# Node phase: four-deep input buffers, split x and table loads, and a staggered block loop unrolled by four

A Trainium2 kernel in raw Bass, reviewed for correctness before it was run.

## The reference

~~~python
import numpy as np
import jax
import jax.numpy as jnp
def _softmax(x, axis=-1):
    return jax.nn.softmax(x, axis=axis)
def _gelu(x):
    return jax.nn.gelu(x, approximate=True)
def _silu(x):
    return jax.nn.silu(x)
def _sigmoid(x):
    return jax.nn.sigmoid(x)
def _layernorm(x, axis=-1, eps=1e-05):
    m = jnp.mean(x, axis=axis, keepdims=True)
    v = jnp.var(x, axis=axis, keepdims=True)
    return (x - m) / jnp.sqrt(v + eps)
def _scatter_add(tgt, idx, src, axis=0):
    return tgt.at[idx].add(src)
def _segment_sum(src, seg, n):
    return jax.ops.segment_sum(src, seg, n)
kernel_name = 'mk_gnn_resnorm_d1_gnn_r32_52b116'
def setup_inputs(seed: int=0):
    np.random.seed(seed)
    _w = jnp.asarray
    def _rec_inputs():
        import jax
        import jax.numpy as jnp
        _gk = jax.random.key(seed)
        x = -0.000202 + 1 * jax.random.normal(jax.random.fold_in(_gk, 1), (50000, 128), jnp.float32)
        src = jax.random.randint(jax.random.fold_in(_gk, 2), (50000,), 0, 50000, jnp.int32)
        dst = jax.random.randint(jax.random.fold_in(_gk, 3), (50000,), 0, 50000, jnp.int32)
        _o = jnp.argsort(dst, stable=True)
        src = src[_o]
        dst = dst[_o]
        edge_attr_16 = 0.000254156 + 0.999948 * jax.random.normal(jax.random.fold_in(_gk, 11), (50000, 16), jnp.float32)
        return (x, src, dst, edge_attr_16)
    x, src, dst, edge_attr_16 = _rec_inputs()
    def _L0_gnn_setup():
        import jax, jax.numpy as jnp
        import numpy as np
        N = 50000
        E = 25000
        D = 128
        DE = 16
        key = jax.random.key(seed)
        ks = jax.random.split(key, 12)
        def lin(k, fan_in, fan_out):
            bound = 1.0 / np.sqrt(fan_in)
            kw, kb = jax.random.split(k)
            W = jax.random.uniform(kw, (fan_in, fan_out), jnp.float32, -bound, bound)
            b = jax.random.uniform(kb, (fan_out,), jnp.float32, -bound, bound)
            return (W, b)
        x = jax.random.normal(ks[0], (N, D), jnp.float32)
        edge_index = jax.random.randint(ks[1], (2, E), 0, N, jnp.int64)
        edge_attr = jax.random.normal(ks[2], (E, DE), jnp.float32)
        eW1, eb1 = lin(ks[3], 2 * D + DE, D)
        eW2, eb2 = lin(ks[4], D, D)
        nW1, nb1 = lin(ks[5], 2 * D, D)
        nW2, nb2 = lin(ks[6], D, D)
        return {'x': x, 'edge_index': edge_index, 'edge_attr': edge_attr, 'eW1': eW1, 'eb1': eb1, 'eW2': eW2, 'eb2': eb2, 'nW1': nW1, 'nb1': nb1, 'nW2': nW2, 'nb2': nb2}
    _L0_gnn_all = _L0_gnn_setup()
    _L0_gnn_in = {k: v for k, v in _L0_gnn_all.items() if k in ('eW1', 'eb1', 'eW2', 'eb2', 'nW1', 'nb1', 'nW2', 'nb2')}
    del _L0_gnn_all
    return {'x': x, 'src': src, 'dst': dst, 'edge_attr_16': edge_attr_16, 'L0_gnn_eW1': _L0_gnn_in['eW1'], 'L0_gnn_eb1': _L0_gnn_in['eb1'], 'L0_gnn_eW2': _L0_gnn_in['eW2'], 'L0_gnn_eb2': _L0_gnn_in['eb2'], 'L0_gnn_nW1': _L0_gnn_in['nW1'], 'L0_gnn_nb1': _L0_gnn_in['nb1'], 'L0_gnn_nW2': _L0_gnn_in['nW2'], 'L0_gnn_nb2': _L0_gnn_in['nb2']}
def reference(x, src, dst, edge_attr_16, L0_gnn_eW1, L0_gnn_eb1, L0_gnn_eW2, L0_gnn_eb2, L0_gnn_nW1, L0_gnn_nb1, L0_gnn_nW2, L0_gnn_nb2):
    import jax
    import jax.numpy as jnp
    def _L0_gnn_ref(x, edge_index, edge_attr, eW1, eb1, eW2, eb2, nW1, nb1, nW2, nb2):
        import jax, jax.numpy as jnp
        import numpy as np
        N = 50000
        E = 25000
        D = 128
        DE = 16
        row, col = (edge_index[0], edge_index[1])
        edge_input = jnp.concatenate([x[row], x[col], edge_attr], axis=-1)
        h = jax.nn.silu(edge_input @ eW1 + eb1)
        m_ij = jax.nn.silu(h @ eW2 + eb2)
        agg = jax.ops.segment_sum(m_ij, row, num_segments=x.shape[0])
        node_input = jnp.concatenate([x, agg], axis=-1)
        update = jax.nn.silu(node_input @ nW1 + nb1) @ nW2 + nb2
        return x + update
    edge_index = jnp.stack([src, dst])
    x = _layernorm(x + _L0_gnn_ref(x, edge_index, edge_attr_16, L0_gnn_eW1, L0_gnn_eb1, L0_gnn_eW2, L0_gnn_eb2, L0_gnn_nW1, L0_gnn_nb1, L0_gnn_nW2, L0_gnn_nb2), axis=-1)
    return x
_drawn_inputs = setup_inputs
def setup_inputs(seed=0):
    import zlib
    import numpy as np
    out = dict(_drawn_inputs(seed))
    spreads = {}
    factors = {'edge_attr_16': 8.0,
     'L0_gnn_eW1': 8.0,
     'L0_gnn_eb1': 23.045,
     'L0_gnn_eW2': 7.953,
     'L0_gnn_eb2': 54.405,
     'L0_gnn_nb1': 8.0,
     'L0_gnn_nb2': 3.605}
    for name, (base, spread) in spreads.items():
        noise = np.random.default_rng([zlib.crc32(name.encode()), seed]).standard_normal(out[name].shape)
        drawn = base * np.exp(spread * noise) if base else spread * noise
        out[name] = jnp.asarray(drawn.astype(out[name].dtype))
    for name, factor in factors.items():
        out[name] = (out[name] * factor).astype(out[name].dtype)
    return out
~~~

## The kernel before

This version passed the check below.

~~~python
from contextlib import ExitStack
import concourse.bass as bass
from concourse import mybir
P = 128
D = 128
TILES = 4
GROUP = TILES * P
ROWS = 8
BLOCK = ROWS * P
EPS = 1e-5
F32 = mybir.dt.float32
I32 = mybir.dt.int32
ALU = mybir.AluOpType
ACT = mybir.ActivationFunctionType
def edge_split(E):
    full = E // GROUP
    rest = E - full * GROUP
    return full, TILES - 1, rest // (TILES - 1)
def node_split(N):
    full = N // BLOCK
    rest = N - full * BLOCK
    return full, [(P, 4), ((rest - 4 * P) // 3, 3)]
def gnn_kernel(nc, x, xT, src, gather_idx, attrT, w1s, w1d, w1a, eb1, w2, eb2, nw1a, nb1, nw1b, nw2, nb2, out):
    N = x.shape[0]
    E = src.shape[0]
    DE = attrT.shape[0]
    FULL, LAST_TILES, LAST_P = edge_split(E)
    GROUPS = FULL + 1
    BLOCKS, ENDS = node_split(N)
    SCATTERED_ALL = 16 * (FULL * TILES + LAST_TILES)
    assert FULL % 2 == 1 and BLOCKS % 2 == 0
    assert FULL * GROUP + LAST_TILES * LAST_P == E
    assert BLOCKS * BLOCK + sum(p * r for p, r in ENDS) == N
    table = nc.dram_tensor("table", (N + GROUP, D), F32, kind="Internal").ap()
    with ExitStack() as ctx:
        def sb(name, shape, dt=F32):
            return ctx.enter_context(nc.sbuf_tensor(name, shape, dt))
        def sem(name):
            return ctx.enter_context(nc.semaphore(name))
        psum = [ctx.enter_context(nc.psum_tensor(f"psum{i}", [P, BLOCK], F32)) for i in range(4)]
        w_src, w_dst, w_e2, w_self, w_agg, w_out = (
            sb(n, [P, D]) for n in ("w_src", "w_dst", "w_e2", "w_self", "w_agg", "w_out"))
        w_attr = sb("w_attr", [DE, D])
        b_e1, b_e2 = sb("b_e1", [P, 1]), sb("b_e2", [P, 1])
        b_n1, b_n2 = sb("b_n1", [P, D]), sb("b_n2", [P, D])
        half_n2 = sb("half_n2", [P, D])
        zero = sb("zero", [P, TILES * D])
        ones = sb("ones", [P, P])
        gate_in, gate = sb("gate_in", [1, 1]), sb("gate", [1, 1])
        ident = sb("ident", [P, P])
        earlier = sb("earlier", [P, 2 * P])
        waste_i = sb("waste_i", [P, TILES], I32)
        waste = sb("waste", [P, TILES])
        minus_half = sb("minus_half", [P, ROWS])
        xT_in = [sb(f"xT_in{s}", [P, BLOCK]) for s in range(2)]
        t_new = [sb(f"t_new{s}", [P, BLOCK]) for s in range(2)]
        gidx = [sb(f"gidx{s}", [P, 2 * TILES], I32) for s in range(2)]
        x_src = [sb(f"x_src{s}", [P, TILES * D]) for s in range(2)]
        x_dst = [sb(f"x_dst{s}", [P, TILES * D]) for s in range(2)]
        src_row = [sb(f"src_row{s}", [P, GROUP], I32) for s in range(2)]
        src_col = [sb(f"src_col{s}", [P, TILES], I32) for s in range(2)]
        attr = [sb(f"attr{s}", [DE, GROUP]) for s in range(2)]
        src_f = [sb(f"src_f{s}", [P, TILES]) for s in range(2)]
        xsT = [sb(f"xsT{s}", [P, GROUP]) for s in range(2)]
        xdT = [sb(f"xdT{s}", [P, GROUP]) for s in range(2)]
        hT = [sb(f"hT{s}", [P, GROUP]) for s in range(2)]
        mT = [sb(f"mT{s}", [P, GROUP]) for s in range(2)]
        q = [sb(f"q{s}", [P, GROUP]) for s in range(2)]
        q_sum = [sb(f"q_sum{s}", [P, GROUP]) for s in range(2)]
        same = [sb(f"same{s}", [P, TILES // 2, 3 * P]) for s in range(2)]
        junk = sb("junk", [P, TILES, 2 * P])
        repeats = [sb(f"repeats{s}", [P, TILES]) for s in range(2)]
        to_waste = [sb(f"to_waste{s}", [P, TILES]) for s in range(2)]
        put_off = [sb(f"put_off{s}", [P, TILES]) for s in range(2)]
        sidx = [sb(f"sidx{s}", [P, TILES], I32) for s in range(2)]
        t_in = [sb(f"t_in{s}", [P, BLOCK]) for s in range(2)]
        x_in = [sb(f"x_in{s}", [P, BLOCK]) for s in range(2)]
        uT = [sb(f"uT{s}", [P, BLOCK]) for s in range(2)]
        base = [sb(f"base{s}", [P, BLOCK]) for s in range(2)]
        y = [sb(f"y{s}", [P, BLOCK]) for s in range(2)]
        y_out = [sb(f"y_out{s}", [P, BLOCK]) for s in range(2)]
        stats = [sb(f"stats{s}", [P, ROWS, 6]) for s in range(2)]
        moments = [sb(f"moments{s}", [P, ROWS, 2]) for s in range(2)]
        var_eps = [sb(f"var_eps{s}", [P, ROWS]) for s in range(2)]
        rstd = [sb(f"rstd{s}", [P, ROWS]) for s in range(2)]
        shift = [sb(f"shift{s}", [P, ROWS]) for s in range(2)]
        s_weights = sem("s_weights")
        s_zero, s_ones, s_consts, s_waste_i, s_waste = (
            sem("s_zero"), sem("s_ones"), sem("s_consts"), sem("s_waste_i"), sem("s_waste"))
        s_half_n2, s_gate_in, s_gate = sem("s_half_n2"), sem("s_gate_in"), sem("s_gate")
        s_waste_rows = sem("s_waste_rows")
        s_xT_in = [sem(f"s_xT_in{s}") for s in range(2)]
        s_table_mm, s_t_new = sem("s_table_mm"), sem("s_t_new")
        s_t_stored = [sem(f"s_t_stored{s}") for s in range(2)]
        s_gidx = [sem(f"s_gidx{s}") for s in range(2)]
        s_edge_in = [sem(f"s_edge_in{s}") for s in range(2)]
        s_gathered = [sem(f"s_gathered{s}") for s in range(2)]
        s_src_turned, s_dst_turned = sem("s_src_turned"), sem("s_dst_turned")
        s_xsT, s_xdT = sem("s_xsT"), sem("s_xdT")
        s_h_mm, s_hT, s_m_mm, s_mT = sem("s_h_mm"), sem("s_hT"), sem("s_m_mm"), sem("s_mT")
        s_q_mm, s_q, s_sum_mm, s_q_sum = sem("s_q_mm"), sem("s_q"), sem("s_sum_mm"), sem("s_q_sum")
        s_src_f, s_same, s_repeats, s_put_off, s_sidx = (
            sem("s_src_f"), sem("s_same"), sem("s_repeats"), sem("s_put_off"), sem("s_sidx"))
        s_scattered = sem("s_scattered")
        s_node_in = [sem(f"s_node_in{s}") for s in range(2)]
        s_t_turned, s_uT, s_upd_mm, s_base, s_y = sem("s_t_turned"), sem("s_uT"), sem("s_upd_mm"), sem("s_base"), sem("s_y")
        s_stats, s_moments, s_var_eps, s_rstd, s_y_out = (
            sem("s_stats"), sem("s_moments"), sem("s_var_eps"), sem("s_rstd"), sem("s_y_out"))
        s_shift, s_y_out_act = sem("s_shift"), sem("s_y_out_act")
        s_out = [sem(f"s_out{s}") for s in range(2)]
        WEIGHT_LOADS = 11
        def dve_rows(r):
            return (3 * r) // 8
        def wait(eng, s, value):
            if not isinstance(value, int) or value > 0:
                eng.wait_ge(s, value)
        def blocks(eng, step):
            def at(b, half, s, shape=(P, ROWS), n0=None):
                step(b, half, s, *shape, b * BLOCK if n0 is None else n0)
            for b in range(2):
                at(b, 0, b)
            with eng.Fori(1, BLOCKS // 2) as k:
                for s in range(2):
                    at(k * 2 + s, k, s)
            n0 = BLOCKS * BLOCK
            for b, shape in enumerate(ENDS, BLOCKS):
                at(b, b // 2, b % 2, shape, n0)
                n0 += shape[0] * shape[1]
        def blocks_staggered(eng, first, second):
            def shape(b):
                return (*ENDS[b - BLOCKS], BLOCKS * BLOCK + sum(p * r for p, r in ENDS[:b - BLOCKS])) \
                    if isinstance(b, int) and b >= BLOCKS else (P, ROWS, b * BLOCK)
            def step(b, half, s):
                if not isinstance(b, int) or b + 1 < BLOCKS + len(ENDS):
                    first(b + 1, half + s, 1 - s, *shape(b + 1))
                second(b, half, s, *shape(b))
            first(0, 0, 0, *shape(0))
            for b in range(2):
                step(b, 0, b)
            with eng.Fori(1, BLOCKS // 2 - 1) as k:
                for s in range(2):
                    step(k * 2 + s, k, s)
            for b in range(BLOCKS - 2, BLOCKS + len(ENDS)):
                step(b, b // 2, b % 2)
        def groups(eng, step):
            for g in range(2):
                step(g, 0, g)
            with eng.Fori(1, FULL // 2 - 1) as k:
                for s in range(2):
                    step(k * 2 + s, k, s)
            for g in range(FULL - 3, GROUPS):
                step(g, g // 2, g % 2)
        def shape_of(g):
            return (LAST_TILES, LAST_P) if isinstance(g, int) and g == FULL else (TILES, P)
        def pairs_of(tiles):
            return [[t for t in (a, a + 1) if t < tiles] for a in range(0, tiles, 2)]
        def rows_of(ap, n0, p, r):
            return ap[bass.ds(n0, p * r), :].rearrange("(p r) d -> p (r d)", p=p)
        def mm_view(g_psum):
            return g_psum[:, 0:GROUP], g_psum[:, GROUP:2 * GROUP]
        p_src, p_dst = mm_view(psum[0])
        p_h, p_m = mm_view(psum[1])
        p_q, p_sum = mm_view(psum[2])
        block = ctx.enter_context(nc.Block())
        @block.sync
        def _(sp):
            for dst_sb, src_dram in ((w_self, nw1a), (w_src, w1s), (w_dst, w1d), (w_attr, w1a), (w_e2, w2),
                                     (w_agg, nw1b), (w_out, nw2)):
                sp.dma_start(dst_sb[:], src_dram).then_inc(s_weights, 16)
            for dst_sb, src_dram in ((b_e1, eb1), (b_e2, eb2)):
                sp.dma_start(dst_sb[:], src_dram.rearrange("(p a) -> p a", a=1)).then_inc(s_weights, 16)
            for dst_sb, src_dram in ((b_n1, nb1), (b_n2, nb2)):
                sp.dma_start(dst_sb[:], src_dram.partition_broadcast(P)).then_inc(s_weights, 16)
            sp.wait_ge(s_zero, 1)
            sp.dma_start(rows_of(table, N, P, TILES), zero[:]).then_inc(s_waste_rows, 16)
            def load_gidx(g, half, s):
                wait(sp, s_gathered[s], half * (2 * TILES * 16))
                sp.dma_start(gidx[s][:], gather_idx[g]).then_inc(s_gidx[s], 16)
            load_gidx(0, 0, 0)
            load_gidx(1, 0, 1)
            def load_xT(b, half, s, p, r, n0):
                wait(sp, s_table_mm, b - 1)
                sp.dma_start(xT_in[s][:, 0:p * r], xT[:, bass.ds(n0, p * r)]).then_inc(s_xT_in[s], 16)
            blocks(sp, load_xT)
            def load_edges(g, half, s):
                tiles, p = shape_of(g)
                n = tiles * p
                wait(sp, s_h_mm, g - 1)
                wait(sp, s_sidx, g - 1)
                e0 = g * GROUP
                sp.dma_start(attr[s][:, 0:n], attrT[:, bass.ds(e0, n)]).then_inc(s_edge_in[s], 16)
                sp.dma_start(src_row[s][:, 0:n], src[bass.ds(e0, n)].partition_broadcast(P)).then_inc(s_edge_in[s], 16)
                sp.dma_start(src_col[s][:], gather_idx[g][:, 0:TILES]).then_inc(s_edge_in[s], 16)
                if not isinstance(g, int) or g + 2 < GROUPS:
                    load_gidx(g + 2, half + 1, s)
            groups(sp, load_edges)
            sp.wait_ge(s_scattered, SCATTERED_ALL)
            def load_nodes(b, half, s, p, r, n0):
                wait(sp, s_t_turned, b - 1)
                wait(sp, s_base, b - 1)
                sp.dma_start(t_in[s][0:p, 0:r * D], rows_of(table, n0, p, r)).then_inc(s_node_in[s], 16)
                sp.dma_start(x_in[s][0:p, 0:r * D], rows_of(x, n0, p, r)).then_inc(s_node_in[s], 16)
            blocks(sp, load_nodes)
            ends = BLOCKS + len(ENDS)
            for s in range(2):
                sp.wait_ge(s_out[s], 16 * ((ends - s + 1) // 2))
        @block.gpsimd
        def _(pool):
            pool.memset(zero[:], 0.0).then_inc(s_zero, 1)
            pool.memset(ones[:], 1.0).then_inc(s_ones, 1)
            pool.memset(earlier[:, 0:P], 1.0).then_inc(s_consts, 1)
            pool.memset(minus_half[:], -0.5).then_inc(s_consts, 1)
            pool.memset(gate_in[:], 0.0).then_inc(s_gate_in, 1)
            pool.iota(waste_i[:], [[P, TILES]], base=N, channel_multiplier=1).then_inc(s_waste_i, 1)
            pool.wait_ge(s_zero, 1)
            pool.wait_ge(s_ones, 1)
            pool.affine_select(out=ident[:], in_=zero[:, 0:P], compare_op=ALU.not_equal, fill=1.0, base=0,
                               pattern=[[-1, P]], channel_multiplier=1).then_inc(s_consts, 1)
            pool.affine_select(out=earlier[:, P:2 * P], in_=ones[:], compare_op=ALU.is_gt, fill=0.0, base=0,
                               pattern=[[-1, P]], channel_multiplier=1).then_inc(s_consts, 1)
            def gather(g, half, s, some):
                tiles, p = shape_of(g)
                for t in some:
                    if t >= tiles:
                        continue
                    for rows, col in ((x_src[s], t), (x_dst[s], TILES + t)):
                        pool.indirect_dma_start(
                            rows[0:p, t * D:(t + 1) * D], None, x[:, :],
                            bass.IndirectOffsetOnAxis(ap=gidx[s][0:p, col:col + 1], axis=0),
                        ).then_inc(s_gathered[s], 16)
            def gather_wait(g, half, s):
                wait(pool, s_gidx[s], (half + 1) * 16)
                wait(pool, s_src_turned, g - 1)
                wait(pool, s_dst_turned, g - 1)
            for g in range(2):
                gather_wait(g, 0, g)
                gather(g, 0, g, range(TILES))
            def table_ready():
                for s in range(2):
                    pool.wait_ge(s_t_stored[s], 16 * (BLOCKS // 2 + 1))
                pool.wait_ge(s_waste_rows, 16)
                pool.wait_ge(s_gate_in, 1)
            def step(g, half, s):
                adds = not (isinstance(g, int) and g == 0)
                more = not isinstance(g, int) or g + 2 < GROUPS
                if isinstance(g, int) and g == 1:
                    table_ready()
                if more:
                    gather_wait(g + 2, half + 1, s)
                if adds:
                    wait(pool, s_sidx, g)
                    wait(pool, s_q_sum, g)
                tiles, p = shape_of(g - 1)
                for n, pair in enumerate(pairs_of(TILES)):
                    if adds:
                        wait(pool, s_scattered, (g - 1) * (TILES * 16) + n * 32)
                        wait(pool, s_gate, (g - 1) * 2 + n)
                        pool.tensor_tensor(gate[:], gate_in[:], gate_in[:], ALU.add).then_inc(s_gate, 1)
                        for t in pair:
                            if t < tiles:
                                pool.indirect_dma_start(
                                    table[:, :], bass.IndirectOffsetOnAxis(ap=sidx[1 - s][0:p, t:t + 1], axis=0),
                                    q_sum[1 - s][0:p, t * D:(t + 1) * D], None, compute_op=ALU.add,
                                ).then_inc(s_scattered, 16)
                    if more:
                        gather(g + 2, half + 1, s, pair)
            groups(pool, step)
            step(GROUPS, GROUPS // 2, GROUPS % 2)
            pool.wait_ge(s_half_n2, 1)
            def node(b, half, s, p, r, n0):
                n = r * D
                wait(pool, s_node_in[s], (half + 1) * 32)
                wait(pool, s_y, b - 1)
                bias = half_n2[0:p, :].unsqueeze(1).to_broadcast([p, r, D])
                v = lambda a: a[0:p, 0:n].rearrange("p (r d) -> p r d", r=r)
                pool.tensor_tensor(v(base[s]), v(x_in[s]), bias, ALU.add).then_inc(s_base, 1)
            def node_rstd(b, half, s, p, r, n0):
                wait(pool, s_var_eps, b + 1)
                wait(pool, s_y_out, b - 1)
                wait(pool, s_y_out_act, b - 1)
                pool.tensor_tensor(rstd[s][0:p, 0:r], var_eps[s][0:p, 0:r], minus_half[0:p, 0:r],
                                   ALU.pow).then_inc(s_rstd, 1)
            blocks_staggered(pool, node, node_rstd)
        @block.tensor
        def _(pe):
            pe.wait_ge(s_weights, 16 * WEIGHT_LOADS)
            def table_mm(b, half, s, p, r, n0):
                wait(pe, s_xT_in[s], (half + 1) * 16)
                wait(pe, s_t_new, b - 1)
                for j in range(r):
                    last = nc.tensor.matmul(psum[s][0:p, j * D:(j + 1) * D], xT_in[s][:, j * p:(j + 1) * p], w_self[:],
                                            start=True, stop=True)
                last.then_inc(s_table_mm, 1)
            blocks(pe, table_mm)
            pe.wait_ge(s_t_new, BLOCKS + len(ENDS))
            pe.wait_ge(s_consts, 4)
            def turn(g, half, s):
                tiles, p = shape_of(g)
                wait(pe, s_gathered[s], half * (32 * TILES) + 32 * tiles)
                for rows, ps, read, done in ((x_src[s], p_src, s_xsT, s_src_turned), (x_dst[s], p_dst, s_xdT, s_dst_turned)):
                    wait(pe, read, g)
                    for t in range(tiles):
                        last = nc.tensor.transpose(ps[:, t * p:(t + 1) * p], rows[0:p, t * D:(t + 1) * D], ident[0:p, 0:p])
                    last.then_inc(done, 1)
            def h_mm(g, half, s):
                tiles, p = shape_of(g)
                n = tiles * p
                wait(pe, s_edge_in[s], (half + 1) * 48)
                wait(pe, s_hT, g)
                nc.tensor.matmul(p_h[:, 0:n], w_attr[:], attr[s][:, 0:n], start=True, stop=False)
                wait(pe, s_xsT, g + 1)
                nc.tensor.matmul(p_h[:, 0:n], w_src[:], xsT[s][:, 0:n], start=False, stop=False)
                wait(pe, s_xdT, g + 1)
                nc.tensor.matmul(p_h[:, 0:n], w_dst[:], xdT[s][:, 0:n], start=False, stop=True).then_inc(s_h_mm, 1)
            def m_mm(g, half, s):
                tiles, p = shape_of(g)
                n = tiles * p
                wait(pe, s_mT, g)
                wait(pe, s_hT, g + 1)
                nc.tensor.matmul(p_m[:, 0:n], w_e2[:], hT[s][:, 0:n], start=True, stop=True).then_inc(s_m_mm, 1)
            def q_mm(g, half, s):
                tiles, p = shape_of(g)
                wait(pe, s_q, g)
                wait(pe, s_mT, g + 1)
                for t in range(tiles):
                    last = nc.tensor.matmul(p_q[0:p, t * D:(t + 1) * D], mT[s][:, t * p:(t + 1) * p], w_agg[:],
                                            start=True, stop=True)
                last.then_inc(s_q_mm, 1)
            def step(g, half, s):
                first = isinstance(g, int) and g == 0
                h_mm(g, half, s)
                before = half - 1 if s == 0 else half
                if not first:
                    q_mm(g - 1, before, 1 - s)
                m_mm(g, half, s)
                if not first:
                    sums(g - 1, before, 1 - s)
                if not isinstance(g, int) or g + 1 < GROUPS:
                    turn(g + 1, half + s, 1 - s)
            def sums(g, half, s):
                tiles, p = shape_of(g)
                wait(pe, s_q_sum, g)
                wait(pe, s_same, g + 1)
                wait(pe, s_q, g + 1)
                for n, pair in enumerate(pairs_of(tiles)):
                    a = pair[0]
                    o = p_sum[0:p, a * D:(a + 1) * D]
                    last = nc.tensor.matmul(o, same[s][0:p, n, 0:p], q[s][0:p, a * D:(a + 1) * D],
                                            start=True, stop=len(pair) == 1)
                    if len(pair) == 2:
                        qb = q[s][0:p, (a + 1) * D:(a + 2) * D]
                        nc.tensor.matmul(o, same[s][0:p, n, P:P + p], qb, start=False, stop=True)
                        last = nc.tensor.matmul(p_sum[0:p, (a + 1) * D:(a + 2) * D], same[s][0:p, n, P + p:P + 2 * p], qb,
                                                start=True, stop=True)
                last.then_inc(s_sum_mm, 1)
            turn(0, 0, 0)
            groups(pe, step)
            q_mm(FULL, FULL // 2, FULL % 2)
            sums(FULL, FULL // 2, FULL % 2)
            pe.wait_ge(s_q_sum, GROUPS)
            def turn_t(b, half, s, p, r, n0):
                wait(pe, s_node_in[s], (half + 1) * 32)
                wait(pe, s_uT, b - 1)
                for j in range(r):
                    last = nc.tensor.transpose(psum[s][:, j * p:(j + 1) * p], t_in[s][0:p, j * D:(j + 1) * D], ident[0:p, 0:p])
                last.then_inc(s_t_turned, 1)
            def upd_mm(b, half, s, p, r, n0):
                wait(pe, s_uT, b + 1)
                wait(pe, s_y, b - 1)
                for j in range(r):
                    last = nc.tensor.matmul(psum[2 + s][0:p, j * D:(j + 1) * D], uT[s][:, j * p:(j + 1) * p], w_out[:],
                                            start=True, stop=True)
                last.then_inc(s_upd_mm, 1)
            blocks_staggered(pe, turn_t, upd_mm)
        @block.scalar
        def _(act):
            def store_t(b, half, s, p, r, n0):
                wait(act, s_t_new, b + 1)
                act.dma_start(rows_of(table, n0, p, r), t_new[s][0:p, 0:r * D]).then_inc(s_t_stored[s], 16)
            blocks(act, store_t)
            act.wait_ge(s_weights, 16 * WEIGHT_LOADS)
            def copy_xd(g, half, s):
                tiles, p = shape_of(g)
                n = tiles * p
                wait(act, s_dst_turned, g + 1)
                wait(act, s_h_mm, g - 1)
                nc.scalar.copy(xdT[s][:, 0:n], p_dst[:, 0:n]).then_inc(s_xdT, 1)
            def step(g, half, s):
                tiles, p = shape_of(g)
                n = tiles * p
                wait(act, s_h_mm, g + 1)
                wait(act, s_m_mm, g - 1)
                nc.scalar.activation(hT[s][:, 0:n], p_h[:, 0:n], ACT.Silu, bias=b_e1[:, 0:1]).then_inc(s_hT, 1)
                wait(act, s_m_mm, g + 1)
                wait(act, s_q_mm, g - 1)
                nc.scalar.activation(mT[s][:, 0:n], p_m[:, 0:n], ACT.Silu, bias=b_e2[:, 0:1]).then_inc(s_mT, 1)
                if not isinstance(g, int) or g + 1 < GROUPS:
                    copy_xd(g + 1, half + s, 1 - s)
            copy_xd(0, 0, 0)
            groups(act, step)
            def silu_t(b, half, s, p, r, n0):
                wait(act, s_t_turned, b + 1)
                wait(act, s_upd_mm, b - 1)
                nc.scalar.activation(uT[s][:, 0:p * r], psum[s][:, 0:p * r], ACT.Silu).then_inc(s_uT, 1)
            def scale_out(b, half, s, p, r, n0):
                wait(act, s_shift, b + 1)
                wait(act, s_out[s], half * 16)
                for j in range(dve_rows(r), r):
                    last = nc.scalar.activation(y_out[s][0:p, j * D:(j + 1) * D], y[s][0:p, j * D:(j + 1) * D],
                                                ACT.Identity, bias=shift[s][0:p, j:j + 1], scale=rstd[s][0:p, j:j + 1])
                last.then_inc(s_y_out_act, 1)
                wait(act, s_y_out_act, b + 1)
                wait(act, s_y_out, b + 1)
                act.dma_start(rows_of(out, n0, p, r), y_out[s][0:p, 0:r * D]).then_inc(s_out[s], 16)
            blocks_staggered(act, silu_t, scale_out)
        @block.vector
        def _(dve):
            dve.wait_ge(s_weights, 16 * WEIGHT_LOADS)
            nc.vector.tensor_scalar(half_n2[:], b_n2[:], 0.5, None, ALU.mult).then_inc(s_half_n2, 1)
            def add_nb1(b, half, s, p, r, n0):
                wait(dve, s_table_mm, b + 1)
                wait(dve, s_t_stored[s], half * 16)
                bias = b_n1[0:p, :].unsqueeze(1).to_broadcast([p, r, D])
                v = lambda a: a[0:p, 0:r * D].rearrange("p (r d) -> p r d", r=r)
                nc.vector.tensor_tensor(v(t_new[s]), v(psum[s]), bias, ALU.add).then_inc(s_t_new, 1)
            blocks(dve, add_nb1)
            dve.wait_ge(s_waste_i, 1)
            nc.vector.tensor_copy(waste[:], waste_i[:]).then_inc(s_waste, 1)
            dve.wait_ge(s_waste, 1)
            dve.wait_ge(s_consts, 4)
            def copy_xs(g, half, s):
                tiles, p = shape_of(g)
                n = tiles * p
                wait(dve, s_src_turned, g + 1)
                wait(dve, s_h_mm, g - 1)
                nc.vector.tensor_copy(xsT[s][:, 0:n], p_src[:, 0:n]).then_inc(s_xsT, 1)
            def copy_q(g, half, s):
                tiles, p = shape_of(g)
                wait(dve, s_q_mm, g + 1)
                wait(dve, s_sum_mm, g - 1)
                nc.vector.tensor_copy(q[s][0:p, 0:tiles * D], p_q[0:p, 0:tiles * D]).then_inc(s_q, 1)
            def copy_sum(g, half, s):
                tiles, p = shape_of(g)
                wait(dve, s_sum_mm, g + 1)
                wait(dve, s_scattered, (g - 1) * (16 * TILES))
                nc.vector.tensor_copy(q_sum[s][0:p, 0:tiles * D], p_sum[0:p, 0:tiles * D]).then_inc(s_q_sum, 1)
            def find_same(g, half, s):
                tiles, p = shape_of(g)
                wait(dve, s_edge_in[s], (half + 1) * 48)
                nc.vector.tensor_copy(src_f[s][0:p, 0:tiles], src_col[s][0:p, 0:tiles]).then_inc(s_src_f, 1)
                wait(dve, s_sum_mm, g - 1)
                dve.wait_ge(s_src_f, g + 1)
                for n, pair in enumerate(pairs_of(tiles)):
                    for i, t in enumerate(pair):
                        o = same[s][0:p, n, i * P:i * P + (i + 1) * p]
                        last = nc.vector.tensor_scalar(o, src_row[s][0:p, pair[0] * p:(t + 1) * p],
                                                       src_f[s][0:p, t:t + 1], None, ALU.is_equal)
                last.then_inc(s_same, 1)
                dve.wait_ge(s_same, g + 1)
                nc.vector.tensor_tensor(to_waste[s][0:p, 0:tiles], waste[0:p, 0:tiles], src_f[s][0:p, 0:tiles],
                                        ALU.subtract)
                for n, pair in enumerate(pairs_of(tiles)):
                    for i, t in enumerate(pair):
                        w = (i + 1) * p
                        last = nc.vector.tensor_tensor_reduce(
                            out=junk[0:p, t, 0:w], in0=same[s][0:p, n, i * P:i * P + w],
                            in1=earlier[0:p, P - i * p:P + p], scale=1.0, scalar=0.0, op0=ALU.mult, op1=ALU.add,
                            accum_out=repeats[s][0:p, t:t + 1])
                last.then_inc(s_repeats, 1)
                dve.wait_ge(s_repeats, g + 1)
                nc.vector.scalar_tensor_tensor(out=put_off[s][0:p, 0:tiles], in0=repeats[s][0:p, 0:tiles], scalar=1.0,
                                               in1=to_waste[s][0:p, 0:tiles], op0=ALU.min, op1=ALU.mult
                                               ).then_inc(s_put_off, 1)
                dve.wait_ge(s_put_off, g + 1)
                wait(dve, s_scattered, (g - 1) * (16 * TILES))
                nc.vector.tensor_tensor(sidx[s][0:p, 0:tiles], put_off[s][0:p, 0:tiles], src_f[s][0:p, 0:tiles],
                                        ALU.add).then_inc(s_sidx, 1)
            def step(g, half, s):
                before = half - 1 if s == 0 else half
                if not (isinstance(g, int) and g == 0):
                    copy_q(g - 1, before, 1 - s)
                    copy_sum(g - 1, before, 1 - s)
                find_same(g, half, s)
                if not isinstance(g, int) or g + 1 < GROUPS:
                    copy_xs(g + 1, half + s, 1 - s)
            copy_xs(0, 0, 0)
            groups(dve, step)
            copy_q(FULL, FULL // 2, FULL % 2)
            copy_sum(FULL, FULL // 2, FULL % 2)
            def moments_of(b, half, s, p, r, n0):
                wait(dve, s_upd_mm, b + 1)
                wait(dve, s_base, b + 1)
                wait(dve, s_y_out, b - 1)
                wait(dve, s_y_out_act, b - 1)
                nc.vector.scalar_tensor_tensor(out=y[s][0:p, 0:r * D], in0=base[s][0:p, 0:r * D], scalar=2.0,
                                               in1=psum[2 + s][0:p, 0:r * D], op0=ALU.mult, op1=ALU.add
                                               ).then_inc(s_y, 1)
                dve.wait_ge(s_y, b + 1)
                for j in range(r):
                    last = nc.vector.bn_stats(stats[s][0:p, j, :], y[s][0:p, j * D:(j + 1) * D])
                last.then_inc(s_stats, 1)
                dve.wait_ge(s_half_n2, 1)
                dve.wait_ge(s_stats, b + 1)
                for j in range(r):
                    last = nc.vector.bn_aggr(moments[s][0:p, j, :], stats[s][0:p, j, :])
                last.then_inc(s_moments, 1)
                dve.wait_ge(s_moments, b + 1)
                nc.vector.tensor_scalar(var_eps[s][0:p, 0:r], moments[s][0:p, 0:r, 1], EPS, None, ALU.add
                                        ).then_inc(s_var_eps, 1)
            def normalise(b, half, s, p, r, n0):
                dve.wait_ge(s_rstd, b + 1)
                nc.vector.scalar_tensor_tensor(out=shift[s][0:p, 0:r], in0=moments[s][0:p, 0:r, 0], scalar=-1.0,
                                               in1=rstd[s][0:p, 0:r], op0=ALU.mult, op1=ALU.mult).then_inc(s_shift, 1)
                wait(dve, s_out[s], half * 16)
                for j in range(dve_rows(r)):
                    last = nc.vector.tensor_scalar(y_out[s][0:p, j * D:(j + 1) * D], y[s][0:p, j * D:(j + 1) * D],
                                                   moments[s][0:p, j, 0:1], rstd[s][0:p, j:j + 1],
                                                   ALU.subtract, ALU.mult)
                last.then_inc(s_y_out, 1)
            blocks_staggered(dve, moments_of, normalise)
def kernel(**inputs):
    import numpy as np
    import concourse.bacc as bacc
    from concourse.bass_utils import run_bass_kernel_spmd
    a = {k: np.asarray(v) for k, v in inputs.items()}
    x, src, dst = a["x"], a["src"], a["dst"]
    N, E = x.shape[0], src.shape[0]
    full, last_tiles, last_p = edge_split(E)
    def by_partition(idx):
        o = np.zeros((full + 1, P, TILES), idx.dtype)
        o[:full] = idx[:full * GROUP].reshape(full, TILES, P).transpose(0, 2, 1)
        o[full, :last_p, :last_tiles] = idx[full * GROUP:].reshape(last_tiles, last_p).T
        return o
    blocks, ends = node_split(N)
    parts, n0 = [], 0
    for p, r in [(P, ROWS)] * blocks + ends:
        parts.append(x[n0:n0 + p * r].reshape(p, r, D).transpose(2, 1, 0).reshape(D, p * r))
        n0 += p * r
    eW1, nW1 = a["L0_gnn_eW1"], a["L0_gnn_nW1"]
    arrays = {
        "x_d": x, "xT_d": np.concatenate(parts, axis=1), "src_d": src,
        "gather_idx_d": np.concatenate([by_partition(src), by_partition(dst)], axis=2),
        "attrT_d": a["edge_attr_16"].T,
        "w1s_d": eW1[:D], "w1d_d": eW1[D:2 * D], "w1a_d": eW1[2 * D:], "eb1_d": a["L0_gnn_eb1"],
        "w2_d": a["L0_gnn_eW2"], "eb2_d": a["L0_gnn_eb2"],
        "nw1a_d": nW1[:D], "nb1_d": a["L0_gnn_nb1"], "nw1b_d": nW1[D:],
        "nw2_d": a["L0_gnn_nW2"], "nb2_d": a["L0_gnn_nb2"],
    }
    arrays = {k: np.ascontiguousarray(v) for k, v in arrays.items()}
    nc = bacc.Bacc("TRN2", target_bir_lowering=False, num_devices=1)
    args = [nc.dram_tensor(k, v.shape, mybir.dt.from_np(v.dtype), kind="ExternalInput").ap() for k, v in arrays.items()]
    out = nc.dram_tensor("out", (N, D), F32, kind="ExternalOutput").ap()
    gnn_kernel(nc, *args, out)
    r = run_bass_kernel_spmd(nc, [arrays], core_ids=[0])
    return r.results[0]["out"]
~~~

## The change

The node phase loads a block of x rows and a block of table rows for every 1024 nodes, and two buffers of each let the loads run only a little ahead of the compute. This version gives `t_in`, `x_in` and `s_node_in` four slots. `blocks_staggered` is unrolled by four and hands each step a slot of two (`s`, `half`) and a slot of four (`s4`, `quarter`). The sync engine issues the x load of a block one step ahead of its table load, and each load now waits only for the consumer of its own buffer.

~~~diff
--- before.py
+++ after.py
@@ -72,10 +72,10 @@
         repeats = [sb(f"repeats{s}", [P, TILES]) for s in range(2)]
         to_waste = [sb(f"to_waste{s}", [P, TILES]) for s in range(2)]
         put_off = [sb(f"put_off{s}", [P, TILES]) for s in range(2)]
         sidx = [sb(f"sidx{s}", [P, TILES], I32) for s in range(2)]
-        t_in = [sb(f"t_in{s}", [P, BLOCK]) for s in range(2)]
-        x_in = [sb(f"x_in{s}", [P, BLOCK]) for s in range(2)]
+        t_in = [sb(f"t_in{s}", [P, BLOCK]) for s in range(4)]
+        x_in = [sb(f"x_in{s}", [P, BLOCK]) for s in range(4)]
         uT = [sb(f"uT{s}", [P, BLOCK]) for s in range(2)]
         base = [sb(f"base{s}", [P, BLOCK]) for s in range(2)]
         y = [sb(f"y{s}", [P, BLOCK]) for s in range(2)]
         y_out = [sb(f"y_out{s}", [P, BLOCK]) for s in range(2)]
@@ -101,9 +101,9 @@
         s_q_mm, s_q, s_sum_mm, s_q_sum = sem("s_q_mm"), sem("s_q"), sem("s_sum_mm"), sem("s_q_sum")
         s_src_f, s_same, s_repeats, s_put_off, s_sidx = (
             sem("s_src_f"), sem("s_same"), sem("s_repeats"), sem("s_put_off"), sem("s_sidx"))
         s_scattered = sem("s_scattered")
-        s_node_in = [sem(f"s_node_in{s}") for s in range(2)]
+        s_node_in = [sem(f"s_node_in{s}") for s in range(4)]
         s_t_turned, s_uT, s_upd_mm, s_base, s_y = sem("s_t_turned"), sem("s_uT"), sem("s_upd_mm"), sem("s_base"), sem("s_y")
         s_stats, s_moments, s_var_eps, s_rstd, s_y_out = (
             sem("s_stats"), sem("s_moments"), sem("s_var_eps"), sem("s_rstd"), sem("s_y_out"))
         s_shift, s_y_out_act = sem("s_shift"), sem("s_y_out_act")
@@ -126,23 +126,25 @@
             for b, shape in enumerate(ENDS, BLOCKS):
                 at(b, b // 2, b % 2, shape, n0)
                 n0 += shape[0] * shape[1]
         def blocks_staggered(eng, first, second):
-            def shape(b):
-                return (*ENDS[b - BLOCKS], BLOCKS * BLOCK + sum(p * r for p, r in ENDS[:b - BLOCKS])) \
-                    if isinstance(b, int) and b >= BLOCKS else (P, ROWS, b * BLOCK)
-            def step(b, half, s):
+            def at(step, b, k, j):
+                shape = (P, ROWS, b * BLOCK)
+                if isinstance(b, int) and b >= BLOCKS:
+                    shape = (*ENDS[b - BLOCKS], BLOCKS * BLOCK + sum(p * r for p, r in ENDS[:b - BLOCKS]))
+                step(b, k * 2 + j // 2, k + j // 4, j % 2, j % 4, *shape)
+            def both(b, k, j):
                 if not isinstance(b, int) or b + 1 < BLOCKS + len(ENDS):
-                    first(b + 1, half + s, 1 - s, *shape(b + 1))
-                second(b, half, s, *shape(b))
-            first(0, 0, 0, *shape(0))
-            for b in range(2):
-                step(b, 0, b)
-            with eng.Fori(1, BLOCKS // 2 - 1) as k:
-                for s in range(2):
-                    step(k * 2 + s, k, s)
-            for b in range(BLOCKS - 2, BLOCKS + len(ENDS)):
-                step(b, b // 2, b % 2)
+                    at(first, b + 1, k, j + 1)
+                at(second, b, k, j)
+            at(first, 0, 0, 0)
+            for b in range(4):
+                both(b, 0, b)
+            with eng.Fori(1, BLOCKS // 4 - 1) as k:
+                for j in range(4):
+                    both(k * 4 + j, k, j)
+            for b in range(BLOCKS - 4, BLOCKS + len(ENDS)):
+                both(b, b // 4, b % 4)
         def groups(eng, step):
             for g in range(2):
                 step(g, 0, g)
             with eng.Fori(1, FULL // 2 - 1) as k:
@@ -194,14 +196,15 @@
                 if not isinstance(g, int) or g + 2 < GROUPS:
                     load_gidx(g + 2, half + 1, s)
             groups(sp, load_edges)
             sp.wait_ge(s_scattered, SCATTERED_ALL)
-            def load_nodes(b, half, s, p, r, n0):
-                wait(sp, s_t_turned, b - 1)
-                wait(sp, s_base, b - 1)
-                sp.dma_start(t_in[s][0:p, 0:r * D], rows_of(table, n0, p, r)).then_inc(s_node_in[s], 16)
-                sp.dma_start(x_in[s][0:p, 0:r * D], rows_of(x, n0, p, r)).then_inc(s_node_in[s], 16)
-            blocks(sp, load_nodes)
+            def load_x(b, half, quarter, s, s4, p, r, n0):
+                wait(sp, s_base, b - 3)
+                sp.dma_start(x_in[s4][0:p, 0:r * D], rows_of(x, n0, p, r)).then_inc(s_node_in[s4], 16)
+            def load_t(b, half, quarter, s, s4, p, r, n0):
+                wait(sp, s_t_turned, b - 3)
+                sp.dma_start(t_in[s4][0:p, 0:r * D], rows_of(table, n0, p, r)).then_inc(s_node_in[s4], 16)
+            blocks_staggered(sp, load_x, load_t)
             ends = BLOCKS + len(ENDS)
             for s in range(2):
                 sp.wait_ge(s_out[s], 16 * ((ends - s + 1) // 2))
         @block.gpsimd
@@ -266,16 +269,16 @@
                         gather(g + 2, half + 1, s, pair)
             groups(pool, step)
             step(GROUPS, GROUPS // 2, GROUPS % 2)
             pool.wait_ge(s_half_n2, 1)
-            def node(b, half, s, p, r, n0):
+            def node(b, half, quarter, s, s4, p, r, n0):
                 n = r * D
-                wait(pool, s_node_in[s], (half + 1) * 32)
+                wait(pool, s_node_in[s4], (quarter + 1) * 32)
                 wait(pool, s_y, b - 1)
                 bias = half_n2[0:p, :].unsqueeze(1).to_broadcast([p, r, D])
                 v = lambda a: a[0:p, 0:n].rearrange("p (r d) -> p r d", r=r)
-                pool.tensor_tensor(v(base[s]), v(x_in[s]), bias, ALU.add).then_inc(s_base, 1)
-            def node_rstd(b, half, s, p, r, n0):
+                pool.tensor_tensor(v(base[s]), v(x_in[s4]), bias, ALU.add).then_inc(s_base, 1)
+            def node_rstd(b, half, quarter, s, s4, p, r, n0):
                 wait(pool, s_var_eps, b + 1)
                 wait(pool, s_y_out, b - 1)
                 wait(pool, s_y_out_act, b - 1)
                 pool.tensor_tensor(rstd[s][0:p, 0:r], var_eps[s][0:p, 0:r], minus_half[0:p, 0:r],
@@ -357,15 +360,15 @@
             groups(pe, step)
             q_mm(FULL, FULL // 2, FULL % 2)
             sums(FULL, FULL // 2, FULL % 2)
             pe.wait_ge(s_q_sum, GROUPS)
-            def turn_t(b, half, s, p, r, n0):
-                wait(pe, s_node_in[s], (half + 1) * 32)
+            def turn_t(b, half, quarter, s, s4, p, r, n0):
+                wait(pe, s_node_in[s4], (quarter + 1) * 32)
                 wait(pe, s_uT, b - 1)
                 for j in range(r):
-                    last = nc.tensor.transpose(psum[s][:, j * p:(j + 1) * p], t_in[s][0:p, j * D:(j + 1) * D], ident[0:p, 0:p])
+                    last = nc.tensor.transpose(psum[s][:, j * p:(j + 1) * p], t_in[s4][0:p, j * D:(j + 1) * D], ident[0:p, 0:p])
                 last.then_inc(s_t_turned, 1)
-            def upd_mm(b, half, s, p, r, n0):
+            def upd_mm(b, half, quarter, s, s4, p, r, n0):
                 wait(pe, s_uT, b + 1)
                 wait(pe, s_y, b - 1)
                 for j in range(r):
                     last = nc.tensor.matmul(psum[2 + s][0:p, j * D:(j + 1) * D], uT[s][:, j * p:(j + 1) * p], w_out[:],
@@ -397,13 +400,13 @@
                 if not isinstance(g, int) or g + 1 < GROUPS:
                     copy_xd(g + 1, half + s, 1 - s)
             copy_xd(0, 0, 0)
             groups(act, step)
-            def silu_t(b, half, s, p, r, n0):
+            def silu_t(b, half, quarter, s, s4, p, r, n0):
                 wait(act, s_t_turned, b + 1)
                 wait(act, s_upd_mm, b - 1)
                 nc.scalar.activation(uT[s][:, 0:p * r], psum[s][:, 0:p * r], ACT.Silu).then_inc(s_uT, 1)
-            def scale_out(b, half, s, p, r, n0):
+            def scale_out(b, half, quarter, s, s4, p, r, n0):
                 wait(act, s_shift, b + 1)
                 wait(act, s_out[s], half * 16)
                 for j in range(dve_rows(r), r):
                     last = nc.scalar.activation(y_out[s][0:p, j * D:(j + 1) * D], y[s][0:p, j * D:(j + 1) * D],
@@ -486,9 +489,9 @@
             copy_xs(0, 0, 0)
             groups(dve, step)
             copy_q(FULL, FULL // 2, FULL % 2)
             copy_sum(FULL, FULL // 2, FULL % 2)
-            def moments_of(b, half, s, p, r, n0):
+            def moments_of(b, half, quarter, s, s4, p, r, n0):
                 wait(dve, s_upd_mm, b + 1)
                 wait(dve, s_base, b + 1)
                 wait(dve, s_y_out, b - 1)
                 wait(dve, s_y_out_act, b - 1)
@@ -506,9 +509,9 @@
                 last.then_inc(s_moments, 1)
                 dve.wait_ge(s_moments, b + 1)
                 nc.vector.tensor_scalar(var_eps[s][0:p, 0:r], moments[s][0:p, 0:r, 1], EPS, None, ALU.add
                                         ).then_inc(s_var_eps, 1)
-            def normalise(b, half, s, p, r, n0):
+            def normalise(b, half, quarter, s, s4, p, r, n0):
                 dve.wait_ge(s_rstd, b + 1)
                 nc.vector.scalar_tensor_tensor(out=shift[s][0:p, 0:r], in0=moments[s][0:p, 0:r, 0], scalar=-1.0,
                                                in1=rstd[s][0:p, 0:r], op0=ALU.mult, op1=ALU.mult).then_inc(s_shift, 1)
                 wait(dve, s_out[s], half * 16)
~~~

## The check

The check is the build for the chip, then a run in the instruction-level simulator with its race detector on. The run must end, and the outputs must be finite and agree with the reference within bounds. The ways it can end:

A. it passes
B. a data race: two accesses to the same memory (SBUF, PSUM or DRAM) that nothing orders, a PSUM bank conflict among them
C. a semaphore race: a wait that different increments can meet, or an increment or clear that is not ordered with a wait and can change what the wait sees
D. deadlock or hang: instructions wait on each other for ever, whether the build finds the cycle, the simulator stops, or the run times out
E. NaN or inf turns up in an output or on the way
F. wrong values: finite, but they differ from the reference by more than the check allows
G. a read of memory that was never written or still holds another tile's data, or an access out of bounds
H. the build refuses the kernel: no space, an operand or instruction that the hardware rules do not allow, or a check of the builder such as low-precision accumulation
I. the chip stops the program with an error

## The review, before the run

**Block walk.** N = 50000 gives BLOCKS = 48 and ENDS = [(128, 4), (112, 3)], so there are 50 blocks.
- The prologue, `at(first, 0, 0, 0)` and then `for b in range(4)`, runs `second` on 0–3 and `first` on 0–4.
- `Fori(1, 11)` covers b = 4..43. Its end is exclusive, as the old `Fori(1, 23)` covering 2..45 shows.
- The tail runs 44..49, so no block is skipped or repeated. BLOCKS is divisible by 4, which the assert does not check but which holds here.

**Slot arithmetic.**
- `at(first, b + 1, k, j + 1)` with j = 3 gives half = 2k+2, quarter = k+1, s = 0, s4 = 0, which is right for block 4k+4.
- Block 48 comes from k = 11, j = 4: half 24, quarter 12, slot 0.
- Block 49 comes from k = 12, j = 1: half 24, quarter 12, slot 1.
- The largest dynamic block is 44, so a loop trip never needs an ENDS shape.
- All ten step functions take the new argument list.

**`x_in[s4]`.** SP writes it and Pool reads it in `node`. `wait(sp, s_base, b - 3)` means that base of b-4 has finished, and b-4 is the previous user of that slot.

**`t_in[s4]`.** SP writes it and PE reads it in `turn_t`. `wait(sp, s_t_turned, b - 3)` means that the last transpose of b-4 has finished. The smallest dynamic value is 1, for `load_t(4)`; non-positive values arise only for Python ints and are skipped.

**`s_node_in[s4]`, the place that deserves the least trust.** Each block adds 16 for x and 16 for the table, and both consumers wait for `(quarter + 1) * 32`.
- `load_x(b+4)` can be issued once Pool has finished base(b), while PE may still be about to wait in `turn_t(b)`.
- Base(b) itself waited for the full 32 of block b, so x(b+4) cannot stand in for a missing t(b).
- The next total needs both x(b+4) and t(b+4), because x(b+8) needs base(b+4).
- PE's lower threshold may already be exceeded when it waits, but it cannot have been met early.
- The passing version already contains this pattern. DVE waits for `s_scattered` at `(g - 1) * (16 * TILES)` while scatter g-1 may be adding beyond that value.
- The final values are 13·32 = 416 for slots 0 and 1, and 12·32 = 384 for slots 2 and 3. They match the waits.

**Deadlock.** SP issues x(b+1) before t(b). The x load waits for base(b-3), which needs x and t of b-3, both issued earlier, and `s_y` of b-5. The wait in `load_t(b)` needs turn(b-4), whose inputs were also issued earlier. No wait refers to a later load.

**Orderings that the old joint wait might have supplied.** Each remaining reuse has its own unchanged wait:
- `psum[s]` by `s_uT` b-1, and `psum[2+s]` by `s_y` b-1.
- `base` by `s_y` b-1, and `uT` by `s_upd_mm` b-1.
- `y`, `moments`, `rstd` and `shift` by `s_y_out` and `s_y_out_act` b-1.
- `y_out` by `s_out[s]` at `half * 16`.

**DRAM table.** Every table load still follows `sp.wait_ge(s_scattered, SCATTERED_ALL)`. The x rows are an input that nobody writes.

**Space.** Four extra [128, 1024] fp32 tensors add 16 KiB per partition, for a total near 140 KiB. The Trainium skill's SBUF page gives about 208 KiB usable. About 58 semaphores are used of the 256 on the core, of which some are reserved.

**Uninitialised data.** The end blocks load exactly `[0:p, 0:r*D]` and read the same range. All ten functions receive p, r and n0 from one place.

**Numerics.** The arithmetic and its order are unchanged.

**Build.** The unrolled bodies use more register expressions of the form k·4 + c. SP's loop now has eight dynamically addressed loads, the same number as its edge loop. That is a small residual risk.

Chances: A 90%, B 3%, C 3%, D 1%, E 0.5%, F 1%, G 0.5%, H 1%, I 0%.

Forecast: A

## The result

The version passed the check.

## Why

The earlier version passed and this one passes, so the question is why the new slot counts and new load order are safe. The simulator result confirms the outcome. The reasons below come from the code.

**Buffer reuse.** `x_in[s4]` is written by SP and read by Pool's `node`. Block b reuses the slot of block b-4. `wait(sp, s_base, b - 3)` passes only when blocks 0 to b-4 have been added, which includes that slot's reader. `wait(sp, s_t_turned, b - 3)` does the same for `t_in[s4]` and PE. With `b - 4` in either line, the load could overwrite a slot that is still being read, which is a data race (not run); for the table load this is so at blocks 4 and 49, since elsewhere the x load issued before it already waits for a base that follows that turn.

**One semaphore, two loads.** Each block adds 32 to `s_node_in[s4]`, 16 for x and 16 for the table. Both readers use `(quarter + 1) * 32`.
- SP can issue x of block b+4 before PE has turned block b, because that load waits only for `s_base`.
- Pool's `node` waits for the full 32 of block b, although it reads only `x_in`. So base of block b is counted only after table block b has landed, and the early 16 cannot replace a missing table load.
- PE may then find a count above its threshold, but the threshold was already met by block b's own loads.
- Splitting the semaphore total so that Pool waited only for its x share would have broken this: x of b+4 could then have filled the count that PE takes for table block b (not run).

**The slot of four against the slot of two.** `at` passes `k * 2 + j // 2` as `half` and `k + j // 4` as `quarter`. The j = 4 case matters, since `first` runs one block ahead: k = 11, j = 4 gives block 48 half 24, quarter 12 and slot 0. Using `half` in the node-input waits would make block 2 wait for 64 on slot 2. The missing 32 come from block 6, whose x load needs base of block 2, so the run would hang (not run).

**Issue order on SP.** `blocks_staggered(sp, load_x, load_t)` issues x of b+1 before the table load of b. The x load of b+1 waits for base of b-3. Pool reaches that base after `node_rstd` of b-5. That in turn needs moments and updates of b-5, and PE issues update b-5 after turn b-4. Every load that this chain needs was issued earlier on SP. A wait of `b` in `load_x` would need base of b-1, whose table load stands behind the waiting x load, and the queue would stop (not run).

**Everything else.** `psum`, `base`, `uT`, `y`, `moments`, `rstd`, `shift` and `y_out` keep their two slots and their old waits. Table loads still stand behind `sp.wait_ge(s_scattered, SCATTERED_ALL)`. The loop covers blocks 4 to 43, with 0–3 and 44–49 outside it, so no block is lost.

**Not settled.** Only the pass is shown. No run shows whether the deeper buffers save time, and none leaves out a wait to show that it is needed. The code also needs BLOCKS to be a multiple of four, while the assert asks only for an even number; 48 satisfies both.

## On a chip

The Trainium skill's DMA page says that partial semaphore counts do not tell which bytes have landed; the code waits only for block b's full 32 and issues the next x load on that semaphore after Pool has seen that total, so that hazard looks closed. Nothing shown gives a chip run or a timing, so the benefit of the deeper prefetch stays open.

## The review in hindsight

The forecast was right. The deciding step was the work on `s_node_in[s4]`: "Base(b) itself waited for the full 32 of block b, so x(b+4) cannot stand in for a missing t(b)." That found a place where the split loads could have gone wrong, and the wait that closes it. The slot arithmetic was also counted with real numbers for blocks 48 and 49.

One gap is real but harmless. The deadlock paragraph follows the semaphore waits of SP but does not walk the in-order queues of the consumers, which also run one block ahead: Pool does `node` of b+1 before `node_rstd` of b, and PE does `turn_t` of b+1 before `upd_mm` of b. Those queue positions add needs of their own, for example turn b-4 before update b-5. Following them gives the same answer, because those loads were also issued earlier.

## What to carry to other kernels

When buffers are deepened, recompute each reuse wait from the slot count, and check the count passed to every waiter, including the step that runs one block ahead across a loop trip. When two loads share one semaphore and are issued under separate waits, ask whether the next use's early load can fill the count for this use's late one; here a reader that waits for the full total before freeing its slot prevents it. When loads are reordered on one queue, check that no wait depends on a load further down that queue, including through the in-order queues of the consumers.
